# A change to a kernel

A Trainium2 kernel in Tile for eight cores. Each change is traced through the code before it is run; then its result is given, and at the end why.

## The inputs

From the reference program:

~~~python
kernel_name = 'mk_recurrent_d1_jaxref_r8_442af5'
~~~

The reference program's inputs, by name, type and shape, before any split over the cores:

~~~text
L0_attn_x: bfloat16 [2, 1024, 512]
L0_attn_Wq: bfloat16 [512, 512]
L0_attn_Wkv: bfloat16 [512, 256]
L0_attn_Wo: bfloat16 [512, 512]
L0_attn_bo: bfloat16 [512]
L0_ffn_gate_w: bfloat16 [1376, 512]
L0_ffn_up_w: bfloat16 [1376, 512]
L0_ffn_down_w: bfloat16 [512, 1376]
L0_ffn_gate_a: bfloat16 [16, 512]
L0_ffn_gate_b: bfloat16 [1376, 16]
L0_ffn_up_a: bfloat16 [16, 512]
L0_ffn_up_b: bfloat16 [1376, 16]
L0_ffn_down_a: bfloat16 [16, 1376]
L0_ffn_down_b: bfloat16 [512, 16]
~~~

## The kernel

This version passes the check below. Lines that stand in the diff are not repeated here, as marked.

~~~python
import concourse.bass as bass
import concourse.tile as tile
from concourse import mybir
BF = mybir.dt.bfloat16
F16 = mybir.dt.float16
F32 = mybir.dt.float32
ALU = mybir.AluOpType
ACTF = mybir.ActivationFunctionType
PSUM = bass.MemoryType.PSUM
D = 512
HID = 1376
SH = HID // 8
# ... lines 13 to 19 stand in the diff
    return {}
def hw(t):
    return 128 if t < 10 else HID - 1280
def kernel(tc: tile.TileContext, ins: dict, outs: list) -> None:
    nc = tc.nc
    ins = {k: v[:] for k, v in ins.items()}
    x = ins["L0_attn_x"]
    out = outs[0][:]
    pid = nc.partition_id()
    c = pid % 4
    b = pid // 4
# ... lines 31 to 354 stand in the diff
                cc.wait_inc(recv, inc, acquire=[every[t][:]])
            for bb in range(2):
                nc.sync.dma_start(
# ... lines 358 to 381 stand in the diff
~~~

## The check

Each version is built for the chip and then run in the instruction-level simulator with its race detector on. The run must end, and the outputs must be finite and agree with the reference within bounds. A version can fail by a data race, a semaphore race, a deadlock, NaN or inf, wrong values, a read of memory that it has not written, or a refusal by the build. The simulator fills memory that was never written with NaN and refuses most reads of bytes that still belong to an earlier tile. Tile gives a tile its slot at its first write; tiles of one tag take their slots in the order in which the code first writes them, while other ready work may be reordered; a deadlock over slots is found when the kernel is built.

## Change 1, to the kernel above

~~~diff
--- before.py
+++ after.py
@@ -13,7 +13,7 @@
 RANK = 16
 NT = 11
 SBW = 2 * 4 * SH + NT * 64
-SHIFT = 280.0
+SHIFT = 320.0
 EPS = 1e-5
 GROUPS = [list(range(8))]
 def input_shard_spec():
@@ -31,324 +31,295 @@
     with (
         tc.tile_pool(name="const", bufs=1) as cp,
         tc.tile_pool(name="work", bufs=2) as wp,
-        tc.tile_pool(name="pp", bufs=4) as pp,
+        tc.tile_pool(name="pp", bufs=6) as pp,
         tc.tile_pool(name="ps_s", bufs=2, space=PSUM) as ps_s,
-        tc.tile_pool(name="ps_a", bufs=1, space=PSUM) as ps_a,
+        tc.tile_pool(name="ps_a", bufs=2, space=PSUM) as ps_a,
         tc.tile_pool(name="ps_m", bufs=2, space=PSUM) as ps_m,
+        tc.manual_schedule(),
     ):
+        ve, ac, gp, pe = nc.vector, nc.scalar, nc.gpsimd, nc.tensor
         xown = cp.tile([128, 2, 512], BF, name="xown")
         xv = x.rearrange("b (t i f) d -> b f i t d", t=2, i=128, f=4)
         nc.sync.dma_start(out=xown[:, 0, :], in_=xv[bass.ds(b, 1), bass.ds(c, 1), :, 0, :])
-        nc.scalar.dma_start(out=xown[:, 1, :], in_=xv[bass.ds(b, 1), bass.ds(c, 1), :, 1, :])
+        ac.dma_start(out=xown[:, 1, :], in_=xv[bass.ds(b, 1), bass.ds(c, 1), :, 1, :])
         wkv = cp.tile([128, 4, 256], BF, name="wkv")
         nc.sync.dma_start(out=wkv[:], in_=ins["L0_attn_Wkv"].rearrange("(k p) n -> p k n", p=128))
         wq = cp.tile([128, 4, 512], BF, name="wq")
-        nc.scalar.dma_start(out=wq[:], in_=ins["L0_attn_Wq"].rearrange("(k p) n -> p k n", p=128))
-        gw = {}
-        ga = {}
-        gb = {}
+        ac.dma_start(out=wq[:], in_=ins["L0_attn_Wq"].rearrange("(k p) n -> p k n", p=128))
+        gw, ga, gb = {}, {}, {}
         for n in ("gate", "up"):
             gw[n] = cp.tile([86, 2, 512], BF, name=f"{n}w")
-            nc.sync.dma_start(
-                out=gw[n][:],
-                in_=ins[f"L0_ffn_{n}_w"][bass.ds(pid * SH, SH), :].rearrange("(f p) d -> p f d", p=86),
-            )
             ga[n] = cp.tile([16, 512], BF, name=f"{n}a")
-            nc.gpsimd.dma_start(out=ga[n][:], in_=ins[f"L0_ffn_{n}_a"])
             gb[n] = cp.tile([86, 2, 16], BF, name=f"{n}b")
-            nc.gpsimd.dma_start(
-                out=gb[n][:],
-                in_=ins[f"L0_ffn_{n}_b"][bass.ds(pid * SH, SH), :].rearrange("(f p) d -> p f d", p=86),
-            )
         dw = cp.tile([64, HID], BF, name="dw")
+        da = cp.tile([16, HID], BF, name="da")
+        db = cp.tile([64, 16], BF, name="db")
+        wo = cp.tile([128, 8, 512], BF, name="wo")
+        def fsl(n):
+            return ins[n][bass.ds(pid * SH, SH), :].rearrange("(f p) d -> p f d", p=86)
+        for n in ("gate", "up"):
+            nc.sync.dma_start(out=gb[n][:], in_=fsl(f"L0_ffn_{n}_b"))
+            ac.dma_start(out=ga[n][:], in_=ins[f"L0_ffn_{n}_a"])
+        nc.sync.dma_start(out=db[:], in_=ins["L0_ffn_down_b"][bass.ds(pid * 64, 64), :])
+        for n in ("gate", "up"):
+            nc.sync.dma_start(out=gw[n][:], in_=fsl(f"L0_ffn_{n}_w"))
         nc.sync.dma_start(out=dw[:], in_=ins["L0_ffn_down_w"][bass.ds(pid * 64, 64), :])
-        da = cp.tile([16, HID], BF, name="da")
-        nc.gpsimd.dma_start(out=da[:], in_=ins["L0_ffn_down_a"])
-        db = cp.tile([64, 16], BF, name="db")
-        nc.gpsimd.dma_start(out=db[:], in_=ins["L0_ffn_down_b"][bass.ds(pid * 64, 64), :])
+        nc.sync.dma_start(out=da[:], in_=ins["L0_ffn_down_a"])
+        ones_f = cp.tile([128, 128], F32, name="ones_f")
+        ident_f = cp.tile([128, 128], F32, name="ident_f")
+        id16 = cp.tile([128, 128], F16, name="id16")
+        idb = cp.tile([128, 128], BF, name="idb")
+        epst = cp.tile([128, 1], F32, name="epst")
+        rowi = cp.tile([128, 1], F32, name="rowi")
+        mrow = cp.tile([128, 4, 32], F32, name="mrow")
+        ve.memset(ones_f[:], 1.0)
+        ve.memset(epst[:], EPS)
+        gp.affine_select(
+            out=ident_f[:], in_=ones_f[:], pattern=[[-1, 128]], compare_op=ALU.is_equal,
+            fill=0.0, base=0, channel_multiplier=1,
+        )
+        for g in range(4):
+            gp.iota(
+                rowi[32 * g : 32 * g + 32, :], pattern=[[0, 1]], base=0, channel_multiplier=1,
+                allow_small_or_imprecise_dtypes=True,
+            )
+        for g in range(4):
+            gp.iota(
+                mrow[32 * g : 32 * g + 32, :, :], pattern=[[1, 4], [4, 32]], base=-g, channel_multiplier=-4,
+                allow_small_or_imprecise_dtypes=True,
+            )
+        ve.memset(wo[:], 0.0)
         wkvv = wkv[:].rearrange("p k (h g a e) -> p k h g a e", h=2, g=4, a=2)
         wk2 = cp.tile([128, 4, 4, 2, 16], BF, name="wk2")
         wv2 = cp.tile([128, 4, 2, 4, 16], BF, name="wv2")
-        for h in range(2):
-            nc.vector.tensor_copy(wk2[:, :, :, h, :], wkvv[:, :, h, :, 0, :])
-            nc.gpsimd.tensor_copy(wv2[:, :, h, :, :], wkvv[:, :, h, :, 1, :])
         wq2 = cp.tile([128, 4, 2, 4, 4, 2, 16], BF, name="wq2")
         wqv = wq[:].rearrange("p k (g h r e) -> p k h r g e", g=4, h=2, r=4)
-        def place_wq(h, eng):
-            for rep in range(4):
-                for z in range(2):
-                    eng.tensor_copy(wq2[:, :, h, rep, :, z, :], wqv[:, :, h, rep])
-        wo = cp.tile([128, 8, 512], BF, name="wo")
-        nc.gpsimd.memset(wo[:], 0.0)
-        for g in range(4):
-            for h in range(2):
-                nc.gpsimd.dma_start(
-                    out=wo[32 * g : 32 * g + 16, 4 * h : 4 * h + 4, :],
-                    in_=ins["L0_attn_Wo"].rearrange("(g h r p) d -> h g p r d", h=2, g=4, r=4, p=16)[h, g],
-                )
-        nc.sync.dma_start(out=wo[16:17, 0, :], in_=ins["L0_attn_bo"].unsqueeze(0))
-        ones_f = cp.tile([128, 128], F32, name="ones_f")
-        nc.gpsimd.memset(ones_f[:], 1.0)
-        ident_f = cp.tile([128, 128], F32, name="ident_f")
-        nc.gpsimd.affine_select(
-            out=ident_f[:], in_=ones_f[:], pattern=[[-1, 128]], compare_op=ALU.is_equal,
-            fill=0.0, base=0, channel_multiplier=1,
-        )
-        id16 = cp.tile([128, 128], F16, name="id16")
-        nc.vector.tensor_copy(id16[:], ident_f[:])
-        idb = cp.tile([128, 128], BF, name="idb")
-        nc.vector.tensor_copy(idb[:], ident_f[:])
-        onesb = cp.tile([128, 32], BF, name="onesb")
-        nc.vector.memset(onesb[:], 1.0)
-        epst = cp.tile([128, 1], F32, name="epst")
-        nc.vector.memset(epst[:], EPS)
-        rowi = cp.tile([128, 32], F32, name="rowi")
-        for g in range(4):
-            nc.gpsimd.iota(
-                rowi[32 * g : 32 * g + 32, :], pattern=[[1, 32]], base=0, channel_multiplier=-1,
-                allow_small_or_imprecise_dtypes=True,
-            )
-        tab = cp.tile([128, 2, 5], F32, name="tab")
-        gp = nc.gpsimd
-        gp.tensor_scalar(tab[:, 0, 0:1], rowi[:, 15:16], 0.0, None, op0=ALU.is_ge)
-        gp.tensor_scalar(tab[:, 1, 0:1], rowi[:, 15:16], 0.0, None, op0=ALU.is_lt)
-        gp.tensor_scalar(tab[:, 0, 2:3], rowi[:, 16:17], 0.0, None, op0=ALU.is_equal)
-        gp.tensor_scalar(tab[:, 1, 2:3], rowi[:, 0:1], 0.0, None, op0=ALU.is_equal)
-        gp.tensor_scalar(tab[:, :, 1:2], tab[:, :, 0:1], -1.0, None, op0=ALU.mult)
-        gp.tensor_scalar(tab[:, :, 3:4], tab[:, :, 2:3], -1.0, 1.0, op0=ALU.mult, op1=ALU.add)
-        gp.tensor_scalar(tab[:, :, 4:5], tab[:, :, 2:3], -SHIFT, None, op0=ALU.mult)
-        sel = cp.tile([128, 5], F32, name="sel")
-        nc.vector.tensor_copy(sel[:].unsqueeze(1), tab[:, bass.ds(b, 1), :])
-        own, nown, e16, qm, qb = (sel[:, i : i + 1] for i in range(5))
-        m4 = cp.tile([128, 4, 32], BF, name="m4")
-        for r in range(4):
-            sl = slice(32 * r, 32 * r + 32)
-            if r > 0:
-                gp.tensor_scalar(
-                    m4[sl, 0:r, :], rowi[sl, :].unsqueeze(1).to_broadcast([32, r, 32]), 1.0, None, op0=ALU.is_ge
-                )
-            gp.tensor_scalar(
-                m4[sl, r:4, :], rowi[sl, :].unsqueeze(1).to_broadcast([32, 4 - r, 32]), 0.0, None, op0=ALU.is_ge
-            )
-        mask = cp.tile([128, 32], BF, name="mask")
-        nc.vector.tensor_copy(mask[:].unsqueeze(1), m4[:, bass.ds(c, 1), :])
-        selv = cp.tile([128, 64], F16, name="selv")
-        nc.vector.tensor_copy(selv[:], id16[:, bass.ds(b * 64, 64)])
+        wqz = wq2[:].rearrange("p k h r g z e -> p (k h r g z e)")
         vaug = cp.tile([128, 2, 8, 4, 32], F16, name="vaug")
         vz = vaug[:].rearrange("p b j g e -> p (b j g) e")
-        nc.gpsimd.memset(vz[:, :, 16:32], 0.0)
-        nc.gpsimd.memset(vz[:, :, 16:17], 1.0)
+        gp.memset(wqz[:, 0:2048], 0.0)
+        gp.memset(wqz[:, 2048:4096], 0.0)
+        tab = cp.tile([128, 2, 4], F32, name="tab")
+        sel = cp.tile([128, 4], F32, name="sel")
+        m4 = cp.tile([128, 4, 32], BF, name="m4")
+        mask = cp.tile([128, 32], BF, name="mask")
+        selv = cp.tile([128, 64], F16, name="selv")
+        esel = cp.tile([128, 4, 32], F32, name="esel")
+        own, nown, e16, qb = (sel[:, i : i + 1] for i in range(4))
         xnT = cp.tile([128, 4, 256], F16, name="xnT")
-        kT = [cp.tile([128, 8, 128], F16, name=f"kT{h}") for h in range(2)]
+        kT = [[cp.tile([128, 4, 128], F16, name=f"kT{h}{q}") for q in range(2)] for h in range(2)]
         qT = [[cp.tile([128, 4, 128], F16, name=f"qT{h}{t}") for t in range(2)] for h in range(2)]
         stats = cp.tile([128, 2, 6], F32, name="stats")
         mv = cp.tile([128, 2, 2], F32, name="mv")
         sd = cp.tile([128, 2], F32, name="sd")
         rs = cp.tile([128, 2], F32, name="rs")
+        kb = cp.tile([128, 2], F32, name="kb")
         kvs = cp.tile([128, 2, 8, 32], F16, name="kvs")
         kraw = cp.tile([128, 8, 8, 32], F16, name="kraw")
         vraw = cp.tile([128, 8, 8, 32], F16, name="vraw")
-        def ln(t):
-            nc.vector.bn_stats(stats[:, t, :], xown[:, t, :])
-            nc.vector.bn_aggr(mv[:, t, :], stats[:, t, :])
-            nc.scalar.activation(sd[:, t : t + 1], mv[:, t, 1:2], ACTF.Sqrt, bias=epst[:])
-            nc.vector.reciprocal(rs[:, t : t + 1], sd[:, t : t + 1])
+        def place_wq(h):
+            for rep in range(4):
+                ve.tensor_copy(wq2[:, :, h, rep, :, bass.ds(b, 1), :].squeeze(3), wqv[:, :, h, rep])
+        ve.tensor_copy(id16[:], ident_f[:])
+        ve.tensor_copy(selv[:], id16[:, bass.ds(b * 64, 64)])
+        for t in range(2):
+            ve.bn_stats(stats[:, t, :], xown[:, t, :])
+            ve.bn_aggr(mv[:, t, :], stats[:, t, :])
+            ac.activation(sd[:, t : t + 1], mv[:, t, 1:2], ACTF.Sqrt, bias=epst[:])
+        warm = cp.tile([128, 1], F32, name="warm")
+        ac.activation(warm[:], sd[:, 1:2], ACTF.Exp, scale=-1.0)
+        xns = []
+        for t in range(2):
+            ve.reciprocal(rs[:, t : t + 1], sd[:, t : t + 1])
             xn = wp.tile([128, 512], F16, name="xn")
-            nc.vector.tensor_scalar(
+            ve.tensor_scalar(
                 xn[:], xown[:, t, :], mv[:, t, 0:1], rs[:, t : t + 1], op0=ALU.subtract, op1=ALU.mult
             )
+            xns.append(xn)
+        for h in range(2):
+            ve.tensor_copy(wk2[:, :, :, h, :], wkvv[:, :, h, :, 0, :])
+        pts = []
+        for t in range(2):
             pt = ps_m.tile([128, 4, 128], F16, name="mt", tag="m")
             for k in range(4):
-                nc.tensor.transpose(pt[:, k, :], xn[:, k * 128 : k * 128 + 128], id16[:])
-            if t == 0:
-                nc.scalar.copy(xnT[:, :, 0:128], pt[:])
-            else:
-                nc.vector.tensor_copy(xnT[:, :, 128:256], pt[:])
-        def proj_kv():
-            pk = ps_m.tile([128, 2, 256], F32, name="mk", tag="m")
-            for a, w in enumerate((wk2, wv2)):
-                for k in range(4):
-                    nc.tensor.matmul(
-                        pk[:, a, :], w[:, k].rearrange("p a b e -> p (a b e)"), xnT[:, k, :],
-                        start=k == 0, stop=k == 3,
-                    )
-            kf = kvs[:].rearrange("p a j s -> p a (j s)")
-            nc.vector.tensor_copy(kf[:, 0, :], pk[:, 0, :])
-            nc.scalar.copy(kf[:, 1, :], pk[:, 1, :])
-            with tc.collective(replica_groups=GROUPS, shared_outs=[kraw[:], vraw[:]], sems=2) as cc:
-                for a, dst in enumerate((kraw, vraw)):
-                    inc = cc.remote_dma_broadcast_einops(
-                        dst[:], kvs[:, a], remote_sem=cc.sems[a], repeat="R p j s -> S p j R s"
-                    )
-                    cc.wait_inc(cc.sems[a], inc, acquire=[dst[:]])
-        def recv_kv():
-            kb = cp.tile([128, 2], F32, name="kb")
-            for h in range(2):
-                nc.vector.tensor_scalar(
-                    kb[:, h : h + 1], kraw[:, 0, 4 * h, 0:1], nown, e16, op0=ALU.mult, op1=ALU.add
-                )
-            for jh in range(2):
-                for h in range(2):
-                    js = slice(4 * jh, 4 * jh + 4)
-                    nc.vector.tensor_scalar(
-                        kT[h][:, js, :].rearrange("p j (c s) -> p j c s", c=4),
-                        kraw[:, js, 4 * h : 4 * h + 4, :], own, kb[:, h : h + 1], op0=ALU.mult, op1=ALU.add,
-                    )
-                    pv = ps_m.tile([128, 4, 64], F32, name="mvv", tag="m")
-                    for jj in range(4):
-                        nc.tensor.matmul(
-                            pv[:, jj, :], vraw[:, 4 * jh + jj, 4 * h : 4 * h + 4, :].rearrange("p c s -> p (c s)"),
-                            selv[:], start=True, stop=True,
-                        )
-                    nc.vector.tensor_copy(vaug[:, h, js, :, 0:16], pv[:].rearrange("p j (g e) -> p j g e", g=4))
-        def proj_q(h, t, on_act):
+                pe.transpose(pt[:, k, :], xns[t][:, k * 128 : k * 128 + 128], id16[:])
+            pts.append(pt)
+        ve.tensor_copy(xnT[:, :, 0:128], pts[0][:])
+        ac.copy(xnT[:, :, 128:256], pts[1][:])
+        for h in range(2):
+            ve.tensor_copy(wv2[:, :, h, :, :], wkvv[:, :, h, :, 1, :])
+        place_wq(0)
+        kf = kvs[:].rearrange("p a j s -> p a (j s)")
+        pk = []
+        for a, w in enumerate((wk2, wv2)):
+            p_ = ps_m.tile([128, 256], F32, name="mk", tag="m")
+            for k in range(4):
+                pe.matmul(
+                    p_[:], w[:, k].rearrange("p a b e -> p (a b e)"), xnT[:, k, :], start=k == 0, stop=k == 3,
+                )
+            pk.append(p_)
+        ve.tensor_copy(kf[:, 0, :], pk[0][:])
+        ac.copy(kf[:, 1, :], pk[1][:])
+        with tc.collective(replica_groups=GROUPS, shared_outs=[kraw[:], vraw[:]], sems=2) as cc:
+            for a, dst in enumerate((kraw, vraw)):
+                inc = cc.remote_dma_broadcast_einops(
+                    dst[:], kvs[:, a], remote_sem=cc.sems[a], repeat="R p j s -> S p j R s"
+                )
+                cc.wait_inc(cc.sems[a], inc, acquire=[dst[:]])
+        ve.tensor_scalar(tab[:, 0, 0:1], rowi[:], 16.0, None, op0=ALU.is_lt)
+        ve.tensor_scalar(tab[:, 1, 0:1], rowi[:], 16.0, None, op0=ALU.is_ge)
+        ve.tensor_scalar(tab[:, 0, 2:3], rowi[:], 16.0, None, op0=ALU.is_equal)
+        ve.tensor_scalar(tab[:, 1, 2:3], rowi[:], 0.0, None, op0=ALU.is_equal)
+        ve.tensor_scalar(tab[:, :, 1:2], tab[:, :, 0:1], -1.0, None, op0=ALU.mult)
+        ve.tensor_scalar(tab[:, :, 3:4], tab[:, :, 2:3], -SHIFT, None, op0=ALU.mult)
+        ve.tensor_copy(sel[:].unsqueeze(1), tab[:, bass.ds(b, 1), :])
+        def q_mm(h, t):
             pq = ps_m.tile([128, 4, 128], F32, name="mq", tag="m")
             for rep in range(4):
                 for k in range(4):
-                    nc.tensor.matmul(
+                    pe.matmul(
                         pq[:, rep, :], wq2[:, k, h, rep].rearrange("p g z e -> p (g z e)"),
                         xnT[:, k, 128 * t : 128 * t + 128], start=k == 0, stop=k == 3,
                     )
-            if on_act:
-                nc.scalar.activation(qT[h][t][:], pq[:], ACTF.Identity, bias=qb, scale=qm)
+                if rep == 1:
+                    yield
+            if t == 0:
+                ac.activation(qT[h][t][:], pq[:], ACTF.Identity, bias=qb)
             else:
-                nc.vector.tensor_scalar(qT[h][t][:], pq[:], qm, qb, op0=ALU.mult, op1=ALU.add)
-        ctxT = [cp.tile([128, 8, 128], BF, name=f"ctx{t}") for t in range(2)]
-        def attend(t, h):
-            O = ps_a.tile([128, 4, 128], F32, name="O")
-            L = ps_a.tile([128, 4, 128], F32, name="L")
-            nj = 4 * (t + 1)
-            for j in range(nj):
-                i0 = max(0, 32 * j - 128 * t)
-                n = 128 - i0
-                for pr in range(2):
-                    S = ps_s.tile([128, 2, 512], F32, name="S")
-                    P = pp.tile([128, 2, 512], BF, name="P")
-                    for gi in range(2):
-                        g = 2 * pr + gi
-                        nc.tensor.matmul(
-                            S[:, gi, 0 : 4 * n].rearrange("p (r n) -> p r n", r=4),
-                            kT[h][32 * g : 32 * g + 32, j, :],
-                            qT[h][t][32 * g : 32 * g + 32, :, i0:128],
-                            start=True, stop=True,
-                        )
-                    nc.scalar.activation(P[:, :, 0 : 4 * n], S[:, :, 0 : 4 * n], ACTF.Exp, scale=0.25)
-                    if 32 * j >= 128 * t:
-                        for gi in range(2):
-                            dv = P[:, gi, 0 : 4 * n].rearrange("p (r n) -> p r n", r=4)[:, :, 0:32]
-                            nc.gpsimd.tensor_tensor(
-                                dv, dv, mask[:].unsqueeze(1).to_broadcast([128, 4, 32]), op=ALU.mult
-                            )
-                    for gi in range(2):
-                        g = 2 * pr + gi
-                        rhs = P[:, gi, 0 : 4 * n].rearrange("p (r n) -> p r n", r=4)
-                        nc.tensor.matmul(
-                            O[32 * g : 32 * g + 32, :, i0:128], vaug[:, h, j, g, :], rhs,
-                            start=j == 0, stop=j == nj - 1, tile_position=(0, 32 * g),
-                        )
-                        nc.tensor.matmul(
-                            L[32 * g : 32 * g + 32, :, i0:128], onesb[:], rhs,
-                            start=j == 0, stop=j == nj - 1, tile_position=(0, 32 * g),
-                        )
-            R = wp.tile([128, 4, 128], F32, name="R")
-            nc.vector.reciprocal(R[:], L[:])
-            nc.vector.tensor_tensor(ctxT[t][:, 4 * h : 4 * h + 4, :], O[:], R[:], op=ALU.mult)
+                ve.tensor_scalar(qT[h][t][:], pq[:], qb, None, op0=ALU.add)
+            yield
+        def k_recv(h, q):
+            if q == 0:
+                ve.tensor_scalar(
+                    kb[:, h : h + 1], kraw[:, 0, 4 * h, 0:1], nown, e16, op0=ALU.mult, op1=ALU.add
+                )
+            ve.tensor_scalar(
+                kT[h][q][:].rearrange("p j (c s) -> p j c s", c=4),
+                kraw[:, 4 * q : 4 * q + 4, 4 * h : 4 * h + 4, :], own, kb[:, h : h + 1], op0=ALU.mult, op1=ALU.add,
+            )
+        def v_recv(h, q):
+            pv = ps_m.tile([128, 4, 64], F32, name="mvv", tag="m")
+            for jj in range(4):
+                pe.matmul(
+                    pv[:, jj, :], vraw[:, 4 * q + jj, 4 * h : 4 * h + 4, :].rearrange("p c s -> p (c s)"),
+                    selv[:], start=True, stop=True,
+                )
+            ve.tensor_copy(vaug[:, h, 4 * q : 4 * q + 4, :, 0:16], pv[:].rearrange("p j (g e) -> p j g e", g=4))
         send = cp.tile([128, SBW], BF, name="send")
         wgu = cp.tile([128, 8, 8, SH], BF, name="wgu")
         wdn = cp.tile([128, 8, NT, 64], BF, name="wdn")
         wguf = wgu[:].rearrange("p a r s -> p a (r s)")
-        def prep_weights():
-            nc.vector.memset(send[96:128, SBW - 64 : SBW], 0.0)
+        bT = cp.tile([16, 2 * SH + 64], BF, name="bT")
+        def prep_bt():
             pb = ps_m.tile([16, 2 * SH + 64], BF, name="mb", tag="m")
             for a, n in enumerate(("gate", "up")):
                 for f in range(2):
-                    nc.tensor.transpose(
+                    pe.transpose(
                         pb[:, a * SH + f * 86 : a * SH + f * 86 + 86], gb[n][:, f, :], idb[0:86, 0:86]
                     )
-            nc.tensor.transpose(pb[:, 2 * SH : 2 * SH + 64], db[:], idb[0:64, 0:64])
-            bT = cp.tile([16, 2 * SH + 64], BF, name="bT")
-            nc.vector.tensor_copy(bT[:], pb[:])
-            for a, n in enumerate(("gate", "up")):
-                for k2 in range(2):
-                    pw = ps_m.tile([128, 2, SH], F32, name="mw", tag="m")
-                    for kk in range(2):
-                        k = 2 * k2 + kk
-                        for f in range(2):
-                            o = pw[:, kk, f * 86 : f * 86 + 86]
-                            nc.tensor.matmul(o, gw[n][:, f, k * 128 : k * 128 + 128], idb[0:86, 0:86], start=True, stop=False)
-                            nc.tensor.matmul(
-                                o, ga[n][:, k * 128 : k * 128 + 128],
-                                bT[:, a * SH + f * 86 : a * SH + f * 86 + 86], start=False, stop=True,
-                            )
-                    o0 = a * 4 * SH + k2 * 2 * SH
-                    nc.vector.tensor_copy(send[:, o0 : o0 + 2 * SH], pw[:].rearrange("p k s -> p (k s)"))
-            for t0, t1 in ((0, 8), (8, 11)):
-                pd = ps_m.tile([128, 8, 64], F32, name="md", tag="m")
-                for t in range(t0, t1):
-                    m = hw(t)
-                    o = pd[0:m, t - t0, :]
-                    nc.tensor.matmul(o, dw[:, 128 * t : 128 * t + m], idb[0:64, 0:64], start=True, stop=False)
-                    nc.tensor.matmul(o, da[:, 128 * t : 128 * t + m], bT[:, 2 * SH :], start=False, stop=True)
-                o0 = 8 * SH + t0 * 64
-                nfull = min(t1, 10) - t0
-                nc.vector.tensor_scalar(
-                    send[:, o0 : o0 + 64 * nfull], pd[:, 0:nfull, :].rearrange("p t d -> p (t d)"), 0.5, None, op0=ALU.mult
-                )
-                if t1 == 11:
-                    nc.vector.tensor_scalar(
-                        send[0:96, SBW - 64 : SBW], pd[0:96, 2, :], 0.5, None, op0=ALU.mult
+            pe.transpose(pb[:, 2 * SH : 2 * SH + 64], db[:], idb[0:64, 0:64])
+            ve.tensor_copy(bT[:], pb[:])
+        def prep_gu(a, n, k2):
+            pw = ps_m.tile([128, 2, SH], F32, name="mw", tag="m")
+            for kk in range(2):
+                k = 2 * k2 + kk
+                for f in range(2):
+                    o = pw[:, kk, f * 86 : f * 86 + 86]
+                    pe.matmul(o, gw[n][:, f, k * 128 : k * 128 + 128], idb[0:86, 0:86], start=True, stop=False)
+                    pe.matmul(
+                        o, ga[n][:, k * 128 : k * 128 + 128],
+                        bT[:, a * SH + f * 86 : a * SH + f * 86 + 86], start=False, stop=True,
                     )
-        def gather_weights():
-            with tc.collective(replica_groups=GROUPS, shared_outs=[wgu[:], wdn[:]], sems=1) as cc:
+            o0 = a * 4 * SH + k2 * 2 * SH
+            ve.tensor_copy(send[:, o0 : o0 + 2 * SH], pw[:].rearrange("p k s -> p (k s)"))
+        def prep_dn(t0, t1):
+            pd = ps_m.tile([128, 8, 64], F32, name="md", tag="m")
+            for t in range(t0, t1):
+                m = hw(t)
+                o = pd[0:m, t - t0, :]
+                pe.matmul(o, dw[:, 128 * t : 128 * t + m], idb[0:64, 0:64], start=True, stop=False)
+                pe.matmul(o, da[:, 128 * t : 128 * t + m], bT[:, 2 * SH :], start=False, stop=True)
+            o0 = 8 * SH + t0 * 64
+            nfull = min(t1, 10) - t0
+            ve.tensor_scalar(
+                send[:, o0 : o0 + 64 * nfull], pd[:, 0:nfull, :].rearrange("p t d -> p (t d)"), 0.5, None, op0=ALU.mult
+            )
+            if t1 == 11:
+                ve.tensor_scalar(
+                    send[0:96, SBW - 64 : SBW], pd[0:96, 2, :], 0.5, None, op0=ALU.mult
+                )
+        def gather_w(which):
+            dst = (wgu, wdn)[which]
+            with tc.collective(replica_groups=GROUPS, shared_outs=[dst[:]], sems=1) as cc:
                 (recv,) = cc.sems
-                inc = cc.remote_dma_broadcast_einops(
-                    wgu[:], send[:, 0 : 8 * SH].rearrange("p (a s) -> p a s", a=8),
-                    remote_sem=recv, repeat="R p a s -> S p a R s",
-                )
-                inc += cc.remote_dma_broadcast_einops(
-                    wdn[:], send[:, 8 * SH :].rearrange("p (t d) -> p t d", d=64),
-                    remote_sem=recv, repeat="R p t d -> S p R t d",
-                )
-                cc.wait_inc(recv, inc, acquire=[wgu[:], wdn[:]])
+                if which == 0:
+                    inc = cc.remote_dma_broadcast_einops(
+                        wgu[:], send[:, 0 : 8 * SH].rearrange("p (a s) -> p a s", a=8),
+                        remote_sem=recv, repeat="R p a s -> S p a R s",
+                    )
+                else:
+                    inc = cc.remote_dma_broadcast_einops(
+                        wdn[:], send[:, 8 * SH :].rearrange("p (t d) -> p t d", d=64),
+                        remote_sem=recv, repeat="R p t d -> S p R t d",
+                    )
+                cc.wait_inc(recv, inc, acquire=[dst[:]])
         hid = cp.tile([128, NT + 1, 256], BF, name="hid")
         g2 = cp.tile([128, 2, 512], F32, name="g2")
+        ctxT = [cp.tile([128, 8, 128], BF, name=f"ctx{t}") for t in range(2)]
         def ffn_up():
+            prev = None
+            def post(t, pg):
+                m = hw(t)
+                th = wp.tile([128, 256], F32, name="th")
+                ac.activation(th[0:m], pg[0:m, 0, :], ACTF.Tanh, scale=0.5)
+                sl = wp.tile([128, 256], F32, name="sl")
+                ve.scalar_tensor_tensor(sl[0:m], th[0:m], 1.0, pg[0:m, 0, :], op0=ALU.add, op1=ALU.mult)
+                ve.tensor_tensor(hid[0:m, t, :], sl[0:m], pg[0:m, 1, :], op=ALU.mult)
             for t in range(NT):
                 m = hw(t)
                 pg = ps_m.tile([128, 2, 256], F32, name="mg", tag="m")
                 for a in range(2):
                     for k in range(4):
-                        nc.tensor.matmul(
+                        pe.matmul(
                             pg[0:m, a, :],
                             wguf[:, 4 * a + k, 128 * t : 128 * t + m], xnT[:, k, :], start=k == 0, stop=k == 3,
                         )
-                th = wp.tile([128, 256], F32, name="th")
-                nc.scalar.activation(th[0:m], pg[0:m, 0, :], ACTF.Tanh, scale=0.5)
-                sl = wp.tile([128, 256], F32, name="sl")
-                nc.vector.scalar_tensor_tensor(sl[0:m], th[0:m], 1.0, pg[0:m, 0, :], op0=ALU.add, op1=ALU.mult)
-                nc.vector.tensor_tensor(hid[0:m, t, :], sl[0:m], pg[0:m, 1, :], op=ALU.mult)
+                    if a == 0:
+                        if prev is not None:
+                            post(*prev)
+                        yield
+                prev = (t, pg)
+                yield
+            post(*prev)
+            yield
         def ffn_down(t):
             pf = ps_m.tile([128, 512], F32, name="mf", tag="m")
             for u in range(NT):
                 m = hw(u)
-                nc.tensor.matmul(
+                pe.matmul(
                     pf[:].rearrange("p (r d) -> p r d", r=8),
                     hid[0:m, u, t * 128 : t * 128 + 128],
                     wdn[0:m, :, u, :],
                     start=u == 0, stop=u == NT - 1,
                 )
+                if u % 3 == 2:
+                    yield
+            yield
             th = wp.tile([128, 512], F32, name="th2")
-            nc.scalar.activation(th[:], pf[:], ACTF.Tanh, scale=0.5)
-            nc.vector.scalar_tensor_tensor(g2[:, t, :], th[:], 1.0, pf[:], op0=ALU.add, op1=ALU.mult)
+            ac.activation(th[:], pf[:], ACTF.Tanh, scale=0.5)
+            ve.scalar_tensor_tensor(g2[:, t, :], th[:], 1.0, pf[:], op0=ALU.add, op1=ALU.mult)
+            yield
         every = [cp.tile([128, 8, 512], BF, name=f"every{t}") for t in range(2)]
         def finish(t):
             po = ps_m.tile([128, 512], F32, name="mo", tag="m")
             for u in range(8):
-                nc.tensor.matmul(po[:], ctxT[t][:, u, :], wo[:, u, :], start=u == 0, stop=u == 7)
+                pe.matmul(po[:], ctxT[t][:, u, :], wo[:, u, :], start=u == 0, stop=u == 7)
+                if u % 3 == 2:
+                    yield
             y = wp.tile([128, 512], F32, name="y")
-            nc.vector.scalar_tensor_tensor(y[:], po[:], 0.5, g2[:, t, :], op0=ALU.mult, op1=ALU.mult)
+            ve.scalar_tensor_tensor(y[:], po[:], 0.5, g2[:, t, :], op0=ALU.mult, op1=ALU.mult)
             yo = wp.tile([128, 512], BF, name="yo")
-            nc.vector.tensor_tensor(yo[:], y[:], xown[:, t, :], op=ALU.add)
+            ve.tensor_tensor(yo[:], y[:], xown[:, t, :], op=ALU.add)
             with tc.collective(replica_groups=GROUPS, shared_outs=[every[t][:]], sems=1) as cc:
                 (recv,) = cc.sems
                 inc = cc.remote_dma_broadcast_einops(every[t][:], yo[:], remote_sem=recv, repeat="R p f -> S p R f")
@@ -358,24 +329,125 @@
                     out=out[bb].rearrange("(t i c) d -> t i c d", t=2, i=128, c=4)[t],
                     in_=every[t][:, 4 * bb : 4 * bb + 4, :],
                 )
-        ln(0)
-        ln(1)
-        proj_kv()
-        place_wq(0, nc.vector)
-        proj_q(0, 0, True)
-        place_wq(1, nc.vector)
-        proj_q(1, 0, True)
-        prep_weights()
-        gather_weights()
-        proj_q(0, 1, True)
-        proj_q(1, 1, True)
-        recv_kv()
-        attend(0, 0)
-        attend(0, 1)
-        attend(1, 0)
-        ffn_up()
-        ffn_down(0)
-        finish(0)
-        ffn_down(1)
-        attend(1, 1)
-        finish(1)
+            yield
+        steps = [(t, h, j) for t in range(2) for h in range(2) for j in range(4 * (t + 1))]
+        Os = {}
+        def s_exp(s, pr):
+            t, h, j = s
+            i0 = max(0, 32 * j - 128 * t)
+            n = 128 - i0
+            S = ps_s.tile([128, 2, 512], F32, name="S")
+            P = pp.tile([128, 2, 512], BF, name="P")
+            for gi in range(2):
+                g = 2 * pr + gi
+                pe.matmul(
+                    S[:, gi, 0 : 4 * n].rearrange("p (r n) -> p r n", r=4),
+                    kT[h][j // 4][32 * g : 32 * g + 32, j % 4, :],
+                    qT[h][t][32 * g : 32 * g + 32, :, i0:128],
+                    start=True, stop=True,
+                )
+            ac.activation(P[:, :, 0 : 4 * n], S[:, :, 0 : 4 * n], ACTF.Exp, scale=0.25)
+            if 32 * j >= 128 * t:
+                dv = P[:, :, 0 : 4 * n].rearrange("p g (r n) -> p g r n", r=4)[:, :, :, 0:32]
+                ve.tensor_tensor(
+                    dv, dv, mask[:].unsqueeze(1).unsqueeze(1).to_broadcast([128, 2, 4, 32]), op=ALU.mult
+                )
+            return P
+        def pv(s, Ps):
+            t, h, j = s
+            i0 = max(0, 32 * j - 128 * t)
+            n = 128 - i0
+            nj = 4 * (t + 1)
+            if j == 0:
+                Os[t, h] = ps_a.tile([128, 4, 128], F32, name="O")
+            O = Os[t, h]
+            for g in range(4):
+                pe.matmul(
+                    O[32 * g : 32 * g + 32, :, i0:128], vaug[:, h, j, g, :],
+                    Ps[g // 2][:, g % 2, 0 : 4 * n].rearrange("p (r n) -> p r n", r=4),
+                    start=j == 0, stop=j == nj - 1, tile_position=(0, 32 * g),
+                )
+        def norm(t, h):
+            osb = wp.tile([128, 4, 128], F32, name="osb")
+            ve.tensor_copy(osb[:], Os[t, h][:])
+            lb = ps_m.tile([128, 4, 128], F32, name="lb", tag="m")
+            pe.matmul(lb[:], esel[:].rearrange("p g e -> p (g e)"), osb[:], start=True, stop=True)
+            R = wp.tile([128, 4, 128], F32, name="R")
+            ve.reciprocal(R[:], lb[:])
+            ve.tensor_tensor(ctxT[t][:, 4 * h : 4 * h + 4, :], osb[:], R[:], op=ALU.mult)
+        def fill0():
+            k_recv(1, 0)
+            prep_bt()
+            yield
+            for a, n in enumerate(("gate", "up")):
+                for k2 in range(2):
+                    prep_gu(a, n, k2)
+                    yield
+            gather_w(0)
+            v_recv(0, 0)
+            yield
+            v_recv(1, 0)
+            yield
+            yield from q_mm(1, 0)
+            prep_dn(0, 8)
+            yield
+            prep_dn(8, 11)
+            gather_w(1)
+            yield
+            yield from q_mm(0, 1)
+            yield from q_mm(1, 1)
+            k_recv(0, 1)
+            v_recv(0, 1)
+            yield
+            k_recv(1, 1)
+            v_recv(1, 1)
+            yield
+        def fill1():
+            yield from ffn_up()
+            yield from ffn_down(0)
+            yield from finish(0)
+            yield from ffn_down(1)
+        def pull(f, n=1):
+            for _ in range(n):
+                if next(f, "end") == "end":
+                    return
+        ve.tensor_copy(idb[:], ident_f[:])
+        ve.memset(send[96:128, SBW - 64 : SBW], 0.0)
+        gp.memset(vz[:, :, 16:32], 0.0)
+        gp.memset(vz[:, :, 16:17], 1.0)
+        for g in range(4):
+            nc.sync.dma_start(
+                out=wo[32 * g : 32 * g + 16, :, :],
+                in_=ins["L0_attn_Wo"].rearrange("(g u p) d -> g p u d", g=4, u=8, p=16)[g],
+            )
+        nc.sync.dma_start(out=wo[16:17, 0, :], in_=ins["L0_attn_bo"].unsqueeze(0))
+        place_wq(1)
+        for _ in q_mm(0, 0):
+            pass
+        ve.tensor_scalar(m4[:], mrow[:], 0.0, None, op0=ALU.is_ge)
+        ve.tensor_copy(mask[:].unsqueeze(1), m4[:, bass.ds(c, 1), :])
+        ve.tensor_copy(
+            esel[:], ident_f[:].rearrange("p (g e) -> p g e", g=4)[:, :, 16:17].to_broadcast([128, 4, 32])
+        )
+        k_recv(0, 0)
+        f0, f1 = fill0(), fill1()
+        old = None
+        for i, s in enumerate(steps):
+            t = s[0]
+            p0 = s_exp(s, 0)
+            pull(f0, 2)
+            if t == 1 and i >= 12:
+                pull(f1, 2)
+            p1 = s_exp(s, 1)
+            if old is not None:
+                pv(*old)
+                if old[0][2] == 4 * old[0][0] + 3:
+                    norm(*old[0][:2])
+            if t == 1 and i >= 12:
+                pull(f1)
+            old = (s, (p0, p1))
+        pv(*old)
+        pull(f1, 100)
+        norm(1, 1)
+        for _ in finish(1):
+            pass
~~~

### Trace

1. The diff, in order.
   - Constants: `SHIFT` goes from 280 to 320.
   - Pools: `pp` goes to 6 buffers, `ps_a` to 2, and `tc.manual_schedule()` is added.
   - Loads: the DMA queues are reordered, and `wo` is now zeroed by VectorE.
   - Masks and selectors: `rowi`, `mrow`, `tab`, `sel` and `esel` are rebuilt. `qm` and `onesb` are gone.
   - Q weights: `wq2` is zeroed, then filled only in the `z = b` half.
   - K and V: `kT` is split by `q`, and `recv_kv` becomes `k_recv(h, q)` and `v_recv(h, q)`.
   - Weight preparation and gathers are split into `prep_bt`, `prep_gu`, `prep_dn` and `gather_w`.
   - `ffn_up`, `ffn_down`, `finish` and `q_mm` become generators.
   - Attention becomes `s_exp`, `pv` and `norm`, driven by a 24-step loop that pulls from `fill0` and `fill1`.

2. PSUM space. `S` is [128, 2, 512] F32, 4 KiB or 2 banks, times 2 buffers gives 4 banks. `O` is one bank, times 2 gives 2. Tag `m` has tiles of at most one bank, times 2 gives 2. The total is 8 of 8 banks, so the separate `L` tile had to go, and it did.

3. Denominator without `L`. Column 16 of each `vaug` block is 1, so row 32g+16 of `O` holds the sum. `esel` is `ident_f` column 32g+16 broadcast over 32 columns, so it is 1 only at partition 32g+16. The `lb` matmul spreads that sum over its 32 rows, in F32 with K=128 and 512 columns: one bank. The writes to `esel` precede the first `norm`.

4. Q rows without `qm`. `place_wq` fills `bass.ds(b, 1)` of the z axis, and `gp.memset(wqz...)` zeroes the other half first. Inside a 32-row group the row is z*16+e. For b=0 the marked row is 16 (`tab[:, 0, 2:3]`), for b=1 row 0. Both lie in the zeroed half, so adding `qb` yields -320 there and leaves the other rows. On the K side `e16` puts 1 on that row, so the exponent shift is -320*0.25 = -80. exp(-80) is about 1.8e-35, still a normal float. `squeeze(3)` acts on p,k,g,z,e and removes z. Sound.

5. Causal mask. `mrow` on partition 32g+s holds c' - g + 4i - 4s, compared with >= 0. That keeps key position 4s+g at or below query position 4i+c', the same relation as the old two-part `m4`. `mask` is written before the first `s_exp`. Nothing wrong here.

6. Tag `m` slots in `ffn_up`. Question: can three tiles be open? At a yield after `a == 0`, `post(*prev)` has already been issued, so only the current `pg` is open; at the other yield only `prev` is. From i=12 the loop pulls 3 per step; `norm(1,0)` at i=16 comes after 12+2 = 14 pulls, with `pg` of t=6 open. `lb` takes the other slot and its reciprocal is issued before the next pull. Two slots suffice, given slots taken from the free pool.

7. Now the order of `fill0` against its consumers, since Tile derives a read-after-write only from a write that the code issues earlier. The yields are:
   - 1: `k_recv(1, 0)` and `prep_bt()`.
   - 2 to 5: the four `prep_gu` calls.
   - 6: `gather_w(0)` and `v_recv(0, 0)`.
   - 7: `v_recv(1, 0)`.
   - 8 and 9: `q_mm(1, 0)`.
   - 10 and 11: the two `prep_dn` calls, with `gather_w(1)`.
   - 12 to 15: the two remaining `q_mm`.
   - 16 and 17: the second-half receives.

8. The loop runs `pull(f0, 2)` between `s_exp(s, 0)` and `s_exp(s, 1)`. At i=0 pulls 1 and 2 run; `old` is None, so there is no `pv`. At i=1 pulls 3 and 4 run, which are `prep_gu("gate", 1)` and `prep_gu("up", 0)`. Then `pv(*old)` runs for step (0, 0, 0).

9. What does that `pv` read? Its stationary operand is `vaug[:, h, j, g, :]` with h=0, j=0: 32 columns per g. The writers of `vaug` issued so far are `gp.memset(vz[:, :, 16:32], 0.0)` and `gp.memset(vz[:, :, 16:17], 1.0)`. Columns 0:16 have one writer only, `ve.tensor_copy(vaug[:, h, 4 * q : 4 * q + 4, :, 0:16], ...)` in `v_recv`. For h=0, q=0 this belongs to pull 6, reached at i=2.

10. Question: is there another `v_recv` call ahead of the loop? Before it stands only `k_recv(0, 0)` with `f0, f1 = fill0(), fill1()`. A generator runs nothing until pulled, so the two memsets are indeed all. Could scheduling put the copy first? Under program order the copy follows the matmul as a write after a read, and is made to wait for it. So columns 0:16 of `vaug[:, 0, 0]` are read unwritten on every schedule, on every core. `vaug` is a fresh tile of `const`, so its bytes are the NaN fill.

11. Consequences: the matmul has `start=True` and writes rows 32g..32g+15 of `O` from those NaN weights; later j accumulate onto them, `norm` copies them to `osb`, and even the `lb` matmul multiplies NaN by zero. Nothing replaces them.

12. The other consumers, briefly. Step (0,1,0) at i=4 needs `qT[1][0]`, pulls 8 and 9. `s_exp(s, 0)` at i=4 is issued after only 8 pulls; the first stops at `rep == 1` of `q_mm(1, 0)`. The `ac.activation` that writes `qT[1][0]` is in pull 9, after that `s_exp`. So a second read before write exists, on `qT10`. For t=1, `qT[0][1]` is in pull 13 at i=6, before i=8, and `kT[0][1]` in pull 16, before i=12.

13. Weighing. The earliest certain fault is `pv` of step 0 at i=1 reading the V part of `vaug` before `v_recv(0, 0)`; the `qT[1][0]` read at i=4 follows. Both are reads of never-written SBUF; NaN further on is the result. No race is involved, since the later writes are ordered after the reads. The forecast is a failure by a read of unwritten memory, with NaN reports the nearest alternative form.

Verdict before the run: it reads memory that it has not written, or goes out of bounds (chance of passing: 4 in 100).

### Result

The version read memory that it had not written, or went out of bounds.

~~~text
concourse.bass_interp.WorkerFailure: Worker process crashed during simulation: 1 (exit code 1), 2 (exit code 1), 3 (exit code 1), 4 (exit code 1), 5 (exit code 1), 6 (exit code 1), 7 (exit code 1), 8 (exit code 1)
Worker 1 raised RuntimeError: Attempt to read data for sbuf tensor vaug_169 (id: 29) accessed memory that's partially uninitialized
(The other workers' errors are in this exception's `raised`, and on stderr.)
~~~

## Why change 1 failed

Another version passed the same check. Against the failing version:

~~~diff
--- before.py
+++ after.py
@@ -379,16 +379,19 @@
             k_recv(1, 0)
             prep_bt()
             yield
-            for a, n in enumerate(("gate", "up")):
-                for k2 in range(2):
-                    prep_gu(a, n, k2)
-                    yield
+            prep_gu(0, "gate", 0)
+            yield
+            v_recv(0, 0)
+            prep_gu(0, "gate", 1)
+            yield
+            prep_gu(1, "up", 0)
+            yield
+            prep_gu(1, "up", 1)
             gather_w(0)
-            v_recv(0, 0)
-            yield
+            yield
+            yield from q_mm(1, 0)
             v_recv(1, 0)
             yield
-            yield from q_mm(1, 0)
             prep_dn(0, 8)
             yield
             prep_dn(8, 11)
~~~

The message names `vaug`, and only `pv` reads it; the one call issued ahead of its writer is the first. `f0` runs only when pulled, and `pull(f0, 2)` takes pulls 1 and 2 at i=0, then 3 and 4 at i=1. In the failing order pull 1 is `k_recv(1, 0)` with `prep_bt()`, and pulls 2 to 5 are the four `prep_gu` calls. `v_recv(0, 0)` comes in pull 6, at i=2.

At i=1, `pv(*old)` for step (0, 0, 0) already reads `vaug[:, h, j, g, :]`. Only the memsets of columns 16:32 and 16:17 precede it, which fits "partially uninitialized". Columns 0:16 are written by the copy in `v_recv` alone. The rule, a read needs an earlier-issued write, follows from the code's order: Tile tracks dependencies through access history, so the later copy can only be ordered after the read.

In the repair `v_recv(0, 0)` moves to pull 3, at i=1 before that `pv`. `yield from q_mm(1, 0)` moves to pulls 6 and 7, and `v_recv(1, 0)` to pull 8 at i=3, ahead of its first reader at i=5. This cures the order rather than silencing the check.

A chip's result would be harmed too (not run): the code makes those matmuls multiply by whatever SBUF holds, and `O` keeps the products.

The trace in hindsight. The forecast was right. Steps 8 to 10 decided it: pulls 3 and 4 at i=1, `v_recv(0, 0)` in pull 6, `pv` between. The result settles the doubt in step 10 about another earlier writer, since the message reports `vaug` partially uninitialized. Step 12's second fault, `qT[1][0]` written in pull 9 at i=4 after `s_exp(s, 0)`, recounts correctly but was not reached. The passing version lacks it: the activation is in pull 7, at i=3. Step 11's spread of NaN was not run, because the read was refused first.

To carry over. When a change turns straight-line code into generators pulled inside a loop, number the pulls per trip and check that each buffer's writer is pulled before its first reader is issued.
